# Layer-0 attention: new order of the per-slot steps, with matching ACT and DVE schedules and batched layer-norm statistics

A Trainium2 kernel in raw Bass, reviewed for correctness before it was run.

## The reference

~~~python
import numpy as np
import jax
import jax.numpy as jnp
def _softmax(x, axis=-1):
    return jax.nn.softmax(x, axis=axis)
def _gelu(x):
    return jax.nn.gelu(x, approximate=True)
def _silu(x):
    return jax.nn.silu(x)
def _sigmoid(x):
    return jax.nn.sigmoid(x)
def _layernorm(x, axis=-1, eps=1e-05):
    m = jnp.mean(x, axis=axis, keepdims=True)
    v = jnp.var(x, axis=axis, keepdims=True)
    return (x - m) / jnp.sqrt(v + eps)
def _scatter_add(tgt, idx, src, axis=0):
    return tgt.at[idx].add(src)
def _segment_sum(src, seg, n):
    return jax.ops.segment_sum(src, seg, n)
kernel_name = 'mk_xattn_ffn_d2_seqx_r4_8c0225'
def setup_inputs(seed: int=0):
    np.random.seed(seed)
    _w = jnp.asarray
    def _rec_inputs():
        import jax
        import jax.numpy as jnp
        _rk = jax.random.key(seed)
        x = 7.22e-05 + 1 * jax.random.normal(jax.random.fold_in(_rk, 1), (8, 256, 512), jnp.float32)
        _lenS = 256 - jax.random.randint(jax.random.fold_in(_rk, 7), (8,), 0, max(1, 256 // 4) + 1, jnp.int32)
        _lenS2 = 256 - jax.random.randint(jax.random.fold_in(_rk, 8), (8,), 0, max(1, 256 // 4) + 1, jnp.int32)
        _ctx_512P = jax.random.normal(jax.random.fold_in(_rk, 11), (8, 16, 128), jnp.float32)
        _ctx_512c = jax.random.dirichlet(jax.random.fold_in(_rk, 511), 0.3 * jnp.ones((16,), jnp.float32), (8, 256))
        _ctx_512t = jnp.einsum('bsk,bkd->bsd', _ctx_512c, _ctx_512P)
        _ctx_512t = _ctx_512t * jax.lax.rsqrt(jnp.mean(jnp.square(_ctx_512t)) + 1e-12) * 0.953939
        ctx_512 = -0.000514642 + 1.00011 * (_ctx_512t + 0.3 * jax.random.normal(jax.random.fold_in(_rk, 611), (8, 256, 128), jnp.float32))
        return (x, ctx_512)
    x, ctx_512 = _rec_inputs()
    def _L0_xattn_setup():
        import jax, jax.numpy as jnp
        import numpy as np
        B, S, H, NH, L = (2, 512, 512, 16, 128)
        HD = H // NH
        key = jax.random.key(seed)
        k1, k2, k3, k4, k5 = jax.random.split(key, 5)
        scale = 0.02
        return {'q': jax.random.normal(k1, (B, S, H), dtype=jnp.float32), 'latent_kv': jax.random.normal(k2, (B, S, L), dtype=jnp.float32), 'Wq': jax.random.normal(k3, (H, H), dtype=jnp.float32) * scale, 'Wkv_expand': jax.random.normal(k4, (2 * H, L), dtype=jnp.float32) * scale, 'Wout': jax.random.normal(k5, (H, H), dtype=jnp.float32) * scale}
    _L0_xattn_all = _L0_xattn_setup()
    _L0_xattn_in = {k: v for k, v in _L0_xattn_all.items() if k in ('Wq', 'Wkv_expand', 'Wout')}
    del _L0_xattn_all
    def _L0_ffn_setup():
        import jax, jax.numpy as jnp
        import numpy as np
        D_MODEL = 512
        D_FF = 2048
        def _act_quant(x):
            scale = 127.0 / jnp.clip(jnp.max(jnp.abs(x), axis=-1, keepdims=True), 1e-05)
            xq = jnp.clip(jnp.round(x * scale), -128.0, 127.0) / scale
            return x + jax.lax.stop_gradient(xq - x)
        def _weight_quant(w):
            scale = 1.0 / jnp.clip(jnp.mean(jnp.abs(w)), 1e-05)
            wq = jnp.clip(jnp.round(w * scale), -1.0, 1.0) / scale
            return w + jax.lax.stop_gradient(wq - w)
        def _bitlinear(x, w):
            return jnp.einsum('bsd,fd->bsf', _act_quant(x), _weight_quant(w))
        key = jax.random.key(seed)
        k_x, k_w1, k_w2 = jax.random.split(key, 3)
        x = jax.random.normal(k_x, (4, 1024, D_MODEL), dtype=jnp.float32)
        W1 = jax.random.normal(k_w1, (D_FF, D_MODEL), dtype=jnp.float32) / np.sqrt(D_MODEL)
        W2 = jax.random.normal(k_w2, (D_MODEL, D_FF), dtype=jnp.float32) / np.sqrt(D_FF)
        return {'x': x, 'W1': W1, 'W2': W2}
    _L0_ffn_all = _L0_ffn_setup()
    _L0_ffn_in = {k: v for k, v in _L0_ffn_all.items() if k in ('W1', 'W2')}
    del _L0_ffn_all
    def _L1_xattn_setup():
        import jax, jax.numpy as jnp
        import numpy as np
        B, S, L = (2, 256, 256)
        DIM_Q, H, K, D_C, D_CQ, R = (512, 16, 128, 128, 384, 64)
        def _rope_tables(seq_len, dim, dtype):
            inv_freq = 1.0 / 10000.0 ** (jnp.arange(0, dim, 2, dtype=dtype) / dim)
            t = jnp.arange(seq_len, dtype=dtype)
            freqs = t[:, None] * inv_freq[None, :]
            sin = jnp.repeat(jnp.sin(freqs), 2, axis=-1)
            cos = jnp.repeat(jnp.cos(freqs), 2, axis=-1)
            return (sin, cos)
        def _rotate_half(x):
            h = x.shape[-1] // 2
            return jnp.concatenate([-x[..., h:], x[..., :h]], axis=-1)
        key = jax.random.key(seed)
        ks = jax.random.split(key, 8)
        s_in = 1.0 / np.sqrt(DIM_Q)
        s_k = 1.0 / np.sqrt(K)
        s_cq = 1.0 / np.sqrt(D_CQ)
        s_c = 1.0 / np.sqrt(D_C)
        return {'hidden_q': jax.random.normal(ks[0], (B, S, DIM_Q), jnp.float32), 'kv_c': jax.random.normal(ks[1], (B, L, D_C), jnp.float32), 'Wq': jax.random.normal(ks[2], (H * K, DIM_Q), jnp.float32) * s_in, 'w_kc_q': jax.random.normal(ks[3], (H, K, D_CQ), jnp.float32) * s_k, 'w_kc_kv': jax.random.normal(ks[4], (H, K, D_C), jnp.float32) * s_k, 'W_qr': jax.random.normal(ks[5], (H, D_CQ, R), jnp.float32) * s_cq / np.sqrt(R), 'W_kr': jax.random.normal(ks[6], (H, D_C, R), jnp.float32) * s_c, 'Wo': jax.random.normal(ks[7], (DIM_Q, H * K), jnp.float32) * s_k}
    _L1_xattn_all = _L1_xattn_setup()
    _L1_xattn_in = {k: v for k, v in _L1_xattn_all.items() if k in ('Wq', 'w_kc_q', 'w_kc_kv', 'W_qr', 'W_kr', 'Wo')}
    del _L1_xattn_all
    def _L1_ffn_setup():
        import jax, jax.numpy as jnp
        import numpy as np
        H = 512
        E = 8
        K = 2
        I = 16
        key = jax.random.key(seed)
        k1, k2, k3, k4 = jax.random.split(key, 4)
        B, T = (2, 1024)
        x = jax.random.normal(k1, (B, T, H), dtype=jnp.float32)
        router_w = jax.random.normal(k2, (E, H), dtype=jnp.float32) / np.sqrt(H)
        down_w = jax.random.normal(k3, (E, I, H), dtype=jnp.float32) / np.sqrt(H)
        up_w = jax.random.normal(k4, (E, H, I), dtype=jnp.float32) / np.sqrt(I)
        return {'x': x, 'router_w': router_w, 'down_w': down_w, 'up_w': up_w}
    _L1_ffn_all = _L1_ffn_setup()
    _L1_ffn_in = {k: v for k, v in _L1_ffn_all.items() if k in ('router_w', 'down_w', 'up_w')}
    del _L1_ffn_all
    return {'x': x, 'ctx_512': ctx_512, 'L0_xattn_Wq': _L0_xattn_in['Wq'], 'L0_xattn_Wkv_expand': _L0_xattn_in['Wkv_expand'], 'L0_xattn_Wout': _L0_xattn_in['Wout'], 'L0_ffn_W1': _L0_ffn_in['W1'], 'L0_ffn_W2': _L0_ffn_in['W2'], 'L1_xattn_Wq': _L1_xattn_in['Wq'], 'L1_xattn_w_kc_q': _L1_xattn_in['w_kc_q'], 'L1_xattn_w_kc_kv': _L1_xattn_in['w_kc_kv'], 'L1_xattn_W_qr': _L1_xattn_in['W_qr'], 'L1_xattn_W_kr': _L1_xattn_in['W_kr'], 'L1_xattn_Wo': _L1_xattn_in['Wo'], 'L1_ffn_router_w': _L1_ffn_in['router_w'], 'L1_ffn_down_w': _L1_ffn_in['down_w'], 'L1_ffn_up_w': _L1_ffn_in['up_w']}
def reference(x, ctx_512, L0_xattn_Wq, L0_xattn_Wkv_expand, L0_xattn_Wout, L0_ffn_W1, L0_ffn_W2, L1_xattn_Wq, L1_xattn_w_kc_q, L1_xattn_w_kc_kv, L1_xattn_W_qr, L1_xattn_W_kr, L1_xattn_Wo, L1_ffn_router_w, L1_ffn_down_w, L1_ffn_up_w):
    import jax
    import jax.numpy as jnp
    def _L0_xattn_ref(q, latent_kv, Wq, Wkv_expand, Wout):
        import jax, jax.numpy as jnp
        import numpy as np
        B, S, H, NH, L = (2, 512, 512, 16, 128)
        HD = H // NH
        b, sq, _ = q.shape
        sk = latent_kv.shape[1]
        qp = q @ Wq.T
        kv = latent_kv @ Wkv_expand.T
        k, v = jnp.split(kv, 2, axis=-1)
        qh = qp.reshape(b, sq, NH, HD).transpose(0, 2, 1, 3)
        kh = k.reshape(b, sk, NH, HD).transpose(0, 2, 1, 3)
        vh = v.reshape(b, sk, NH, HD).transpose(0, 2, 1, 3)
        inv_sqrt_d = 1.0 / jnp.sqrt(jnp.float32(HD))
        scores = jnp.einsum('bhqd,bhkd->bhqk', qh, kh) * inv_sqrt_d
        causal = jnp.tril(jnp.ones((sq, sk), dtype=bool))
        scores = jnp.where(causal, scores, jnp.finfo(scores.dtype).min)
        attn = jax.nn.softmax(scores, axis=-1)
        out = jnp.einsum('bhqk,bhkd->bhqd', attn, vh)
        out = out.transpose(0, 2, 1, 3).reshape(b, sq, H)
        return out @ Wout.T
    def _L0_ffn_ref(x, W1, W2):
        import jax, jax.numpy as jnp
        import numpy as np
        D_MODEL = 512
        D_FF = 2048
        def _act_quant(x):
            scale = 127.0 / jnp.clip(jnp.max(jnp.abs(x), axis=-1, keepdims=True), 1e-05)
            xq = jnp.clip(jnp.round(x * scale), -128.0, 127.0) / scale
            return x + jax.lax.stop_gradient(xq - x)
        def _weight_quant(w):
            scale = 1.0 / jnp.clip(jnp.mean(jnp.abs(w)), 1e-05)
            wq = jnp.clip(jnp.round(w * scale), -1.0, 1.0) / scale
            return w + jax.lax.stop_gradient(wq - w)
        def _bitlinear(x, w):
            return jnp.einsum('bsd,fd->bsf', _act_quant(x), _weight_quant(w))
        h = jax.nn.silu(_bitlinear(x, W1))
        return _bitlinear(h, W2)
    def _L1_xattn_ref(hidden_q, kv_c, Wq, w_kc_q, w_kc_kv, W_qr, W_kr, Wo):
        import jax, jax.numpy as jnp
        import numpy as np
        B, S, L = (2, 256, 256)
        DIM_Q, H, K, D_C, D_CQ, R = (512, 16, 128, 128, 384, 64)
        def _rope_tables(seq_len, dim, dtype):
            inv_freq = 1.0 / 10000.0 ** (jnp.arange(0, dim, 2, dtype=dtype) / dim)
            t = jnp.arange(seq_len, dtype=dtype)
            freqs = t[:, None] * inv_freq[None, :]
            sin = jnp.repeat(jnp.sin(freqs), 2, axis=-1)
            cos = jnp.repeat(jnp.cos(freqs), 2, axis=-1)
            return (sin, cos)
        def _rotate_half(x):
            h = x.shape[-1] // 2
            return jnp.concatenate([-x[..., h:], x[..., :h]], axis=-1)
        b, s, _ = hidden_q.shape
        l = kv_c.shape[1]
        q_hk = (hidden_q @ Wq.T).reshape(b, s, H, K)
        q_big = jnp.einsum('bshk,hkq->bshq', q_hk, w_kc_q)
        sin, cos = _rope_tables(l, D_C, kv_c.dtype)
        kv_rope = kv_c * cos[None] + _rotate_half(kv_c) * sin[None]
        q_r = jnp.einsum('bshq,hqr->bhsr', q_big, W_qr)
        k_r = jnp.einsum('bld,hdr->bhlr', kv_rope, W_kr)
        scores = jnp.einsum('bhsr,bhlr->bhsl', q_r, k_r)
        attn = jax.nn.softmax(scores, axis=-1)
        ctx_c = jnp.einsum('bhsl,bld->bhsd', attn, kv_rope)
        ctx_lat = jnp.einsum('bhsd,hkd->bshk', ctx_c, w_kc_kv)
        out = ctx_lat.reshape(b, s, H * K) @ Wo.T
        return out
    def _L1_ffn_ref(x, router_w, down_w, up_w):
        import jax, jax.numpy as jnp
        import numpy as np
        H = 512
        E = 8
        K = 2
        I = 16
        logits = jnp.einsum('bth,eh->bte', x, router_w)
        weights = jax.nn.softmax(logits, axis=-1)
        top_w, top_idx = jax.lax.top_k(weights, K)
        topk_mask = jnp.sum(jax.nn.one_hot(top_idx, E, dtype=x.dtype), axis=-2)
        gate = weights * topk_mask
        h = jnp.einsum('bth,eih->beti', x, down_w)
        a = jax.nn.silu(h)
        expert_out = jnp.einsum('beti,ehi->beth', a, up_w)
        out = jnp.einsum('beth,bte->bth', expert_out, gate)
        return out
    x = x + _L0_xattn_ref(_layernorm(x, axis=-1), ctx_512, L0_xattn_Wq, L0_xattn_Wkv_expand, L0_xattn_Wout)
    x = x + _L0_ffn_ref(_layernorm(x, axis=-1), L0_ffn_W1, L0_ffn_W2)
    x = x + _L1_xattn_ref(_layernorm(x, axis=-1), ctx_512, L1_xattn_Wq, L1_xattn_w_kc_q, L1_xattn_w_kc_kv, L1_xattn_W_qr, L1_xattn_W_kr, L1_xattn_Wo)
    x = x + _L1_ffn_ref(_layernorm(x, axis=-1), L1_ffn_router_w, L1_ffn_down_w, L1_ffn_up_w)
    return x
_drawn_inputs = setup_inputs
def setup_inputs(seed=0):
    import zlib
    import numpy as np
    out = dict(_drawn_inputs(seed))
    spreads = {}
    factors = {'L0_xattn_Wq': 26.167}
    for name, (base, spread) in spreads.items():
        noise = np.random.default_rng([zlib.crc32(name.encode()), seed]).standard_normal(out[name].shape)
        drawn = base * np.exp(spread * noise) if base else spread * noise
        out[name] = jnp.asarray(drawn.astype(out[name].dtype))
    for name, factor in factors.items():
        out[name] = (out[name] * factor).astype(out[name].dtype)
    return out
~~~

## The kernel before

This version passed the check below.

Parts that the change does not touch are left out, as marked.

~~~python
from contextlib import ExitStack
import concourse.bass as bass
from concourse import mybir
F32 = mybir.dt.float32
F32R = mybir.dt.float32r
BF16 = mybir.dt.bfloat16
U32 = mybir.dt.uint32
ALU = mybir.AluOpType
ACT = mybir.ActivationFunctionType
AX = mybir.AxisListType
P = 128
B, S, D = 8, 256, 512
TPB = S // P
TILES = B * TPB
DC = D // P
CTX = 128
DMA = 16
EPS = 1e-5
H0, HD0 = 16, 32
GROUPS = H0 // 4
F = 2048
FC = F // P
MAGIC = 1.5 * 2.0 ** 23
H1, R1 = 16, 64
PAIRS = H1 // 2
E, EI = 8, 16
def products(pe, out, pairs, start=True, stop=True):
    last = None
    for n, (lh, ll, rh, rl) in enumerate(pairs):
        pe.matmul(out, ll, rh, start=start and n == 0, stop=False)
        pe.matmul(out, lh, rl, start=False, stop=False)
        last = pe.matmul(out, lh, rh, start=False, stop=stop and n == len(pairs) - 1)
    return last
def f32(ap):
    return ap.bitcast(F32)
class Memory:
# ... lines 37 to 43 left out
    def sb(self, name, shape, dt=F32):
        return self.stack.enter_context(self.nc.sbuf_tensor(f"{self.phase}_{name}", shape, dt))
    def ps(self, name, shape, dt=F32):
        return self.stack.enter_context(self.nc.psum_tensor(f"{self.phase}_{name}", shape, dt))
    def sem(self, name):
        return self.stack.enter_context(self.nc.semaphore(f"{self.phase}_{name}"))
    def block(self):
        return self.nc.Block()
class Store:
    UNIT = 4 * 1024
    def __init__(self, nc, memory, units):
        self.nc, self.offset = nc, -(-nc.sbuf_base // 32) * 32
        memory.sb("store", [P, units * self.UNIT // 4])
    def place(self, name, start, shape, dt=F32):
        return self.nc.alloc_sbuf_tensor_at(name, shape, dt, offset=self.offset + start * self.UNIT)[:]
def tile_stats(dve, x_tile, stats, mean_var):
    dve.bn_stats(stats, x_tile)
    dve.drain()
    return dve.bn_aggr(mean_var, stats)
def inverse_deviations(nc, phase, mv, rstd):
    with Memory(nc, phase) as m:
        var = m.sb("var", [P, TILES])
        dev = m.sb("dev", [P, TILES])
        sq = m.sb("sq", [P, TILES])
        var_ready, dev_ready = m.sem("var_ready"), m.sem("dev_ready")
        with m.block() as block:
            @block.vector
            def _(dve):
                dve.tensor_scalar(var[:, :], mv[:, :, 1], EPS, None, ALU.add).then_inc(var_ready, 1)
                dve.wait_ge(dev_ready, 1)
                dve.reciprocal(rstd[:, :], dev[:, :])
                dve.drain()
                dve.tensor_tensor(sq[:, :], rstd[:, :], rstd[:, :], ALU.mult)
                dve.drain()
                dve.tensor_tensor(sq[:, :], sq[:, :], var[:, :], ALU.mult)
                dve.drain()
                dve.tensor_scalar(sq[:, :], sq[:, :], -0.5, 1.5, ALU.mult, ALU.add)
                dve.drain()
                dve.tensor_tensor(rstd[:, :], rstd[:, :], sq[:, :], ALU.mult)
            @block.scalar
            def _(act):
                act.wait_ge(var_ready, 1)
                act.activation(dev[:, :], var[:, :], ACT.Sqrt).then_inc(dev_ready, 1)
SLOTS0 = [["T3'", "proj0", "proj1", "pv3'"],
          ["T0", "proj2", "out0'", "out1'", "pv0"],
          ["T1", "proj3", "v0", "v1", "pv1"],
          ["T2", "lnt0", "lnt1", "pv2"]]
BEGIN0 = ["lnt0", "lnt1", "proj0", "proj1", "proj2", "proj3", "v0", "v1", "lnt0", "lnt1"]
END0 = ["T3'", "pv3'", "out0'", "out1'"]
SPLIT0 = ("lnt", "proj", "pv")
def kind_of(step):
    return step.rstrip("'0123")
def slots_of(is_first=False, prepares=True, turns=True):
    left_out = ([x for slot in SLOTS0 for x in slot if "'" in x] if is_first else []) + (
        [] if prepares else ["proj0", "proj1", "proj2", "proj3", "v0", "v1"]) + ([] if turns else ["lnt0", "lnt1"])
    return [[x for x in slot if x not in left_out] for slot in SLOTS0]
class Numbering:
    def __init__(self):
        full = [x for slot in slots_of() for x in slot if x[0] != "T"]
        first = [x for slot in slots_of(is_first=True) for x in slot if x[0] != "T"]
        self.per = len(full)
        self.per_hi = sum(kind_of(x) in SPLIT0 for x in full)
        self.at0 = len(BEGIN0) - (self.per - len(first))
        self.hi0 = sum(kind_of(x) in SPLIT0 for x in BEGIN0) - (
            self.per_hi - sum(kind_of(x) in SPLIT0 for x in first))
    def begin(self, b, slots, skipped=0, skipped_hi=0):
        out = {}
        n, hi = self.at0 - skipped, self.hi0 - skipped_hi
        if isinstance(b, int) and b == 0:
            n, hi = len(BEGIN0), sum(kind_of(x) in SPLIT0 for x in BEGIN0)
        for slot in slots:
            for x in slot:
                if x[0] == "T":
                    continue
                out[x] = (b * self.per + n, b * self.per_hi + hi, n % 2 if self.per % 2 == 0 else None)
                n += 1
                hi += kind_of(x) in SPLIT0
        return out
def layer0_attention(nc, io, X, mv, rstd, ident, identb, store, w1_raw, w1_in):
    with Memory(nc, "a") as m:
        wq_h, wq_l, wo_h, wo_l = (store.place(name, at, [P, DC, D], F32R)
                                  for name, at in (("wq0_h", 8), ("wq0_l", 10), ("wo0_h", 14), ("wo0_l", 16)))
        wkv_h, wkv_l = store.place("wkv0_h", 12, [P, 2 * D], F32R), store.place("wkv0_l", 13, [P, 2 * D], F32R)
        maskb = m.sb("maskb", [P, P], BF16)
        with Memory(nc, "aw") as w:
# ... lines 129 to 135 left out
            XG = 4
            with w.block() as block:
# ... lines 138 to 159 left out
                def _(dve):
# ... lines 161 to 167 left out
                    for t in range(TILES):
                        dve.bn_aggr(mv[:, t, :], stats[:, t, :])
        inverse_deviations(nc, "as", mv, rstd)
        y = store.place("y0", 26, [P, TPB, D])
        yT_h, yT_l = m.sb("yT_h", [P, DC, S], F32R), m.sb("yT_l", [P, DC, S], F32R)
# ... lines 173 to 182 left out
        c_h, c_l = m.sb("c_h", [P, 4, S], F32R), m.sb("c_l", [P, 4, S], F32R)
        stats, new_mv = m.sb("stats", [P, TPB, 6]), m.sb("new_mv", [P, TPB, 2])
        s_q0, s_q1 = m.ps("s_q0", [P, 4, P]), m.ps("s_q1", [P, 4, S])
        t_k0, t_k1 = m.ps("t_k0", [P, 4, S]), m.ps("t_k1", [P, 4, P])
# ... lines 187 to 191 left out
        scored, maxed, exped, normed = m.sem("scored"), m.sem("maxed"), m.sem("exped"), m.sem("normed")
        turned, evac_act, evac_dve = m.sem("turned"), m.sem("evac_act"), m.sem("evac_dve")
        SCALE = float(HD0) ** -0.5
        numbers = Numbering()
# ... lines 196 to 198 left out
        L = B - 1
# ... lines 200 to 202 left out
        def all_batches(eng, begin, slots, end):
# ... lines 204 to 211 left out
            n, hi = max(v[0] for v in at.values()) + 1, max(v[1] for v in at.values()) + 1
            end({"pv3'": (n, hi, n % 2), "out0'": (n + 1, None, (n + 1) % 2), "out1'": (n + 2, None, n % 2)})
        with m.block() as block:
            @block.sync
            def _(sp):
                def load_context(nb):
                    if not isinstance(nb, int) or nb > 0:
                        sp.wait_ge(ctx_split, nb)
                    sp.dma_start(ctx_raw[:, :], io["ctxT"][:, bass.ts(nb, S)]).then_inc(ctx_in, DMA)
                def stack(b, n_proj3, is_begin=False):
                    sp.wait_ge(work_free, n_proj3 + 1)
# ... lines 223 to 230 left out
                def begin():
                    load_context(0)
                    stack(0, in_begin["proj3", 0][0], True)
                    load_context(1)
                def slots(b, steps, at):
                    if "lnt0" in at:
                        load_context(b + 2)
                    if "proj3" in at:
                        stack(b, at["proj3"][0])
                all_batches(sp, begin, slots, lambda at: None)
            @block.tensor
            def _(pe):
                def scores(b, i):
                    slot = b * 4 + i
                    pe.wait_ge(stacked[i], (b + 1) * 6 * DMA)
                    if not isinstance(slot, int) or slot > 0:
                        pe.wait_ge(exped, 2 * slot - 1)
                    for h in range(4):
                        pe.matmul(s_q0[:, h, :], q_stack[:, i, h, 0:P], k_stack[:, i, h, 0:P], start=True, stop=False)
                        last = pe.matmul(s_q0[:, h, :], identb[:, :], maskb[:, :], start=False, stop=True)
                    last.then_inc(scored, 1)
                    if not isinstance(slot, int) or slot > 0:
                        pe.wait_ge(exped, 2 * slot)
                    for h in range(4):
# ... lines 255 to 257 left out
                def transpose_probs(slot, i):
                    pe.wait_ge(normed, slot + 1)
                    if not isinstance(slot, int) or slot > 0:
                        pe.wait_ge(evac_act, slot)
                        pe.wait_ge(evac_dve, slot)
                    p0 = probs[i % 2][:, 0:4 * P].rearrange("p (h k) -> p h k", h=4)
                    p1 = probs[i % 2][:, 4 * P:12 * P].rearrange("p (h k) -> p h k", h=4)
                    for h in range(4):
                        pe.transpose(t_k0[:, h, 0:P], p0[:, h, :], ident[:, :])
                        last = pe.transpose(t_k0[:, h, P:S], p1[:, h, 0:P], ident[:, :])
                    last.then_inc(turned, 1)
                    for h in range(4):
                        last = pe.transpose(t_k1[:, h, :], p1[:, h, P:S], ident[:, :])
                    last.then_inc(turned, 1)
                def piece(step, n, bank, slot, nb, ready):
                    kind, i = kind_of(step), int(step.strip("'")[-1])
                    out = work[bank]
                    if not isinstance(n, int) or n >= 2:
                        pe.wait_ge(work_free, n - 1)
                    if kind == "lnt":
                        pe.wait_ge(y_ready, nb * TPB + i + 1)
                        for c in range(DC):
                            last = pe.transpose(out[:, c * P:(c + 1) * P], y[:, i, c * P:(c + 1) * P], ident[:, :])
                    elif kind == "proj":
                        if i == 0:
                            pe.wait_ge(work_free, ready)
                            pe.wait_ge(ctx_split, nb + 1)
                        cols = slice(i * P, (i + 1) * P)
                        products(pe, out[:, 0:S], [(wq_h[:, c, cols], wq_l[:, c, cols], yT_h[:, c, :], yT_l[:, c, :])
# ... lines 287 to 291 left out
                    elif kind == "pv":
                        pe.wait_ge(evac_act, slot + 1)
                        if i == 0:
                            pe.wait_ge(v_moved, nb)
                        for h in range(4):
                            head = slice((4 * h + i) * HD0, (4 * h + i + 1) * HD0)
# ... lines 298 to 313 left out
                def begin():
                    for n, x in enumerate(BEGIN0):
                        piece(x, n, n % 2, None, n // 8, in_begin["lnt1", 0][0] + 1)
                def slots(b, steps, at):
                    for i, slot_steps in enumerate(steps):
                        scores(b, i)
                        for x in slot_steps:
                            slot = b * 4 + i - 1
                            if x[0] == "T":
                                transpose_probs(slot, (i - 1) % 4)
                                continue
                            if kind_of(x) == "proj":
                                nb = b + 1
                                ready = in_begin["lnt1", 1][0] + 1 if isinstance(b, int) and b == 0 else (
                                    next(iter(at.values()))[0] - 1)
                            elif kind_of(x) == "lnt":
                                nb, ready = b + 2, None
                            elif kind_of(x) == "out":
                                nb, ready = b - 1, at["pv3'"][0] + 1
                            else:
                                nb, ready = b + 1, None
                            piece(x, at[x][0], at[x][2], slot, nb, ready)
                def end(at):
                    transpose_probs(B * 4 - 1, 3)
                    for x in at:
                        piece(x, at[x][0], at[x][2], B * 4 - 1, B, at["pv3'"][0] + 1)
                all_batches(pe, begin, slots, end)
            @block.scalar
            def _(act):
                act.dma_start(w1_raw, io["w1"].rearrange("(c p) n -> p c n", p=P)).then_inc(w1_in, DMA)
                def split_context(nb, n_v1):
                    act.wait_ge(ctx_in, (nb + 1) * DMA)
                    if n_v1 is not None:
                        act.wait_ge(worked, n_v1 + 1)
                    act.activation(cT_h[:, :], ctx_raw[:, :], ACT.Copy).then_inc(ctx_hi, 1)
                def exponentials(slot, i, part):
                    act.wait_ge(maxed, 2 * slot + part + 1)
                    if part == 0 and (not isinstance(slot, int) or slot >= 2):
                        act.wait_ge(turned, 2 * slot - 2)
                    src, width = ((s_q0, P), (s_q1, S))[part]
                    for h in range(4):
                        at = part * 4 * P + h * width
                        m_at = part * 4 + h
                        last = act.activation(probs[i % 2][:, at:at + width], src[:, h, :], ACT.Exp,
                                              bias=neg_max[:, m_at:m_at + 1], scale=SCALE,
                                              accum_out=sums[:, m_at:m_at + 1])
                    last.then_inc(exped, 1)
                def copy_probs(slot):
                    act.wait_ge(turned, 2 * slot + 1)
                    act.activation(pT[:, :, 0:S], t_k0[:, :, :], ACT.Copy).then_inc(evac_act, 1)
                def split(step, n, bank, nb):
                    kind, i, out = kind_of(step), int(step.strip("'")[-1]), work[bank]
                    act.wait_ge(worked, n + 1)
                    if kind == "lnt":
                        hi = act.activation(yT_h[:, :, i * P:(i + 1) * P], out[:, :].rearrange("p (c t) -> p c t", c=DC),
                                            ACT.Copy)
                    elif kind == "proj":
                        if i == 0 and nb is not None:
                            for s in stacked:
                                act.wait_ge(s, nb * 6 * DMA)
                        hi = act.activation(qk_h[:, :, i, :], out[:, :].rearrange("p (a t) -> p a t", a=2), ACT.Copy)
                    else:
                        hi = act.activation(c_h[:, i, :], out[:, 0:S], ACT.Copy)
                    hi.then_inc(work_hi, 1)
                def move_values(nb):
                    act.wait_ge(v_ready, 2 * (nb + 1))
                    act.activation(V[:], next_V[:], ACT.Copy).then_inc(v_moved, 1)
                def begin():
                    split_context(0, None)
                    for n, x in enumerate(BEGIN0):
                        if n == 8:
                            split_context(1, in_begin["v1", 0][0])
                        if kind_of(x) in SPLIT0:
                            split(x, n, n % 2, None)
                def slots(b, steps, at):
                    for i, slot_steps in enumerate(steps):
                        slot = b * 4 + i
                        todo = [x for x in slot_steps if kind_of(x) in SPLIT0]
                        exponentials(slot, i, 0)
                        if slot_steps[0][0] == "T":
                            copy_probs(slot - 1)
                        for x in todo[:1]:
                            split(x, at[x][0], at[x][2], b + 1)
                        exponentials(slot, i, 1)
                        for x in todo[1:]:
                            split(x, at[x][0], at[x][2], b + 1)
                        if i == 0:
                            move_values(b)
                        if i == 3 and "lnt0" in at:
                            split_context(b + 2, at["v1"][0])
                def end(at):
                    copy_probs(B * 4 - 1)
                    split("pv3'", at["pv3'"][0], at["pv3'"][2], None)
                all_batches(act, begin, slots, end)
            @block.vector
            def _(dve):
                def normalise_y(nb):
                    for t in range(TPB):
                        tile = nb * TPB + t
                        dve.tensor_scalar(y[:, t, :], X[:, bass.ds(tile, 1), :].rearrange("p a d -> p (a d)"),
                                          mv[:, bass.ds(tile, 1), 0:1].rearrange("p a d -> p (a d)"),
                                          rstd[:, bass.ds(tile, 1)], ALU.subtract, ALU.mult).then_inc(y_ready, 1)
                def split_context(nb):
                    dve.wait_ge(ctx_hi, nb + 1)
                    dve.tensor_tensor(cT_l[:, :], ctx_raw[:, :], f32(cT_h[:, :]), ALU.subtract).then_inc(ctx_split, 1)
                def maxima(slot):
                    for part, src in enumerate((s_q0, s_q1)):
                        cols = neg_max[:, 4 * part:4 * part + 4]
                        dve.wait_ge(scored, 2 * slot + part + 1)
                        dve.tensor_reduce(cols, src[:, :, :], AX.X, ALU.max, negate=True)
                        dve.drain()
                        dve.tensor_scalar(cols, cols, SCALE, None, ALU.mult).then_inc(maxed, 1)
                def normalise(slot, i):
                    dve.wait_ge(exped, 2 * slot + 2)
                    dve.reciprocal(inv[:, :], sums[:, :])
                    dve.drain()
                    p0 = probs[i % 2][:, 0:4 * P].rearrange("p (h k) -> p h k", h=4)
                    p1 = probs[i % 2][:, 4 * P:12 * P].rearrange("p (h k) -> p h k", h=4)
                    for h in range(4):
                        dve.tensor_scalar(p0[:, h, :], p0[:, h, :], inv[:, h:h + 1], None, ALU.mult)
                    for h in range(4):
                        last = dve.tensor_scalar(p1[:, h, :], p1[:, h, :], inv[:, 4 + h:5 + h], None, ALU.mult)
                    last.then_inc(normed, 1)
                def copy_probs(slot):
                    dve.wait_ge(turned, 2 * slot + 2)
                    dve.tensor_copy(pT[:, :, S:S + P], t_k1[:, :, :]).then_inc(evac_dve, 1)
                def piece(step, n, n_hi, bank, nb):
                    kind, i, out = kind_of(step), int(step.strip("'")[-1]), work[bank]
                    if kind in SPLIT0:
                        dve.wait_ge(work_hi, n_hi + 1)
                        if kind == "lnt":
                            hi = yT_h[:, :, i * P:(i + 1) * P]
                            lo, src = yT_l[:, :, i * P:(i + 1) * P], out[:, :].rearrange("p (c t) -> p c t", c=DC)
                        elif kind == "proj":
                            hi, lo = qk_h[:, :, i, :], qk_l[:, :, i, :]
                            src = out[:, :].rearrange("p (a t) -> p a t", a=2)
                        else:
                            hi, lo, src = c_h[:, i, :], c_l[:, i, :], out[:, 0:S]
                        dve.tensor_tensor(lo, src, f32(hi), ALU.subtract).then_inc(work_free, 1)
                        return
                    dve.wait_ge(worked, n + 1)
                    if kind == "v":
                        if i == 0 and nb is not None:
                            dve.wait_ge(v_moved, nb)
                        dve.tensor_copy(next_V[:, i, :], out[:, :]).then_inc(work_free, 1)
                        dve.drain().then_inc(v_ready, 1)
                    else:
                        tile = nb * TPB + i
                        xt = X[:, bass.ds(tile, 1), :].rearrange("p a d -> p (a d)")
                        dve.tensor_tensor(xt, xt, out[:, :], ALU.add).then_inc(work_free, 1)
                        dve.drain()
                        dve.bn_stats(stats[:, i, :], xt)
                        dve.drain()
                        dve.bn_aggr(new_mv[:, i, :], stats[:, i, :])
                        dve.drain()
                        dve.tensor_copy(mv[:, bass.ds(tile, 1), :].rearrange("p a d -> p (a d)"), new_mv[:, i, :])
                def begin():
                    normalise_y(0)
                    split_context(0)
                    for n, x in enumerate(BEGIN0):
                        if n == 2:
                            normalise_y(1)
                        if n == 8:
                            split_context(1)
                        piece(x, n, in_begin[x, n // 8][1], n % 2, None)
                def slots(b, steps, at):
                    for i, slot_steps in enumerate(steps):
                        slot = b * 4 + i
                        maxima(slot)
                        if slot_steps[0][0] == "T":
                            copy_probs(slot - 1)
                        rest = [x for x in slot_steps if x[0] != "T"]
                        early = rest[:1] if len(rest) > 1 else []
                        for x in early:
                            piece(x, *at[x], b - 1 if "'" in x else b + 1)
                        normalise(slot, i)
                        for x in rest[len(early):]:
                            piece(x, *at[x], b - 1 if "'" in x else b + 1)
                        if i == 2 and "lnt0" in at:
                            normalise_y(b + 2)
                        if i == 3 and "lnt0" in at:
                            split_context(b + 2)
                def end(at):
                    copy_probs(B * 4 - 1)
                    for x in at:
                        piece(x, *at[x], B - 1)
                all_batches(dve, begin, slots, end)
def quantise_weights(nc, io, w1_raw, w2_raw, w1, w2, mean, w1_in):
    CH = 4
    with Memory(nc, "bw") as w:
        raw, dst = ([a.rearrange("p c n -> p (c n)").rearrange("p (c n) -> p c n", c=CH) for a in pair]
                    for pair in ((w1_raw, w2_raw), (w1, w2)))
        part, total = w.sb("part", [P, 2, CH]), w.sb("total", [P, 2])
        ones, scale = w.sb("ones", [P, P]), w.sb("scale", [P, 2])
        all_sums = w.ps("all_sums", [P, 2])
        w2_in, ones_ready = w.sem("w2_in"), w.sem("ones_ready")
        act_summed, summed, crossed, rounded = w.sem("act_summed"), w.sem("summed"), w.sem("crossed"), w.sem("rounded")
        with w.block() as block:
            @block.sync
            def _(sp):
                for c in range(CH):
                    sp.dma_start(w2_raw[:, c * FC // CH:(c + 1) * FC // CH, :],
                                 io["w2"].rearrange("(k c p) n -> k p c n", p=P, k=CH)[c]).then_inc(w2_in, DMA)
            @block.gpsimd
            def _(pool):
                pool.memset(ones[:, :], 1.0).then_inc(ones_ready, 1)
            def arrived(eng, i):
                if i == 0:
                    eng.wait_ge(w1_in, DMA)
                else:
                    eng.wait_ge(w2_in, CH * DMA)
            @block.tensor
            def _(pe):
                pe.wait_ge(ones_ready, 1)
                for i in range(2):
                    pe.wait_ge(summed, i + 1)
                    pe.matmul(all_sums[:, i:i + 1], ones[:, :], total[:, i:i + 1], start=True, stop=True).then_inc(crossed, 1)
            @block.vector
            def _(dve):
                def sums(i):
                    arrived(dve, i)
                    for c in range(CH // 2):
                        dve.tensor_reduce(part[:, i, c:c + 1], raw[i][:, c, :], AX.X, ALU.add, apply_absolute_value=True)
# ... lines 537 to 560 left out
def layer0_feed_forward(nc, io, X, mv, rstd, ident, identb, store, w1_raw, w1_in, ahead, ahead_in):
    with Memory(nc, "b") as m:
# ... lines 563 to 565 left out
        quantise_weights(nc, io, w1_raw, w2_raw, w1, w2, mean, w1_in)
        inverse_deviations(nc, "bs", mv, rstd)
        y, yr = m.sb("y", [P, D]), m.sb("yr", [P, D])
        xq = [m.sb(f"xq{i}", [P, D], BF16) for i in range(2)]
# ... lines 570 to 574 left out
        amax, unit, q_scale = m.sb("amax", [P, 2]), m.sb("unit", [P, 2]), m.sb("q_scale", [P, 2])
        stats, new_mv = m.sb("stats", [P, 6]), m.sb("new_mv", [P, 2])
        up = m.ps("up", [P, F])
        xT = m.ps("xT", [P, DC, P], BF16)
# ... lines 579 to 584 left out
        HALF = FC // 2
# ... lines 586 to 593 left out
        def has(t, ahead):
            return t is None or 0 <= t + ahead < TILES
        def after(eng, sem, n):
            if not isinstance(n, int) or n > 0:
                eng.wait_ge(sem, n)
        with m.block() as block:
# ... lines 600 to 665 left out
            def _(dve):
# ... lines 667 to 671 left out
                def add_output(t, par):
                    dve.wait_ge(downed, t + 1)
                    xt = X[:, bass.ds(t, 1), :].rearrange("p a d -> p (a d)")
                    dve.scalar_tensor_tensor(xt, down[:, :], s2[:, par:par + 1], xt, ALU.mult, ALU.add
                                             ).then_inc(added, 1)
                def scale_hidden(t, par):
# ... lines 678 to 681 left out
                def quantise_tokens(t, par):
                    after(dve, x_turned, t - 1)
                    dve.tensor_scalar(y[:, :], X[:, bass.ds(t, 1), :].rearrange("p a d -> p (a d)"),
                                      mv[:, bass.ds(t, 1), 0:1].rearrange("p a d -> p (a d)"),
                                      rstd[:, bass.ds(t, 1)], ALU.subtract, ALU.mult)
                    dve.drain()
                    dve.tensor_reduce(amax[:, 0:1], y[:, :], AX.X, ALU.max, apply_absolute_value=True)
# ... lines 689 to 694 left out
                def quantise_hidden(t):
                    dve.wait_ge(h_rounded, t + 1)
                    after(dve, h_turned, 2 * t)
                    dve.tensor_scalar(hq[:, :], hr[:, :], -MAGIC, 127.0, ALU.add, ALU.min).then_inc(h_quant, 1)
                def new_stats(t):
                    xt = X[:, bass.ds(t, 1), :].rearrange("p a d -> p (a d)")
                    tile_stats(dve, xt, stats[:, :], new_mv[:, :])
                    dve.drain()
                    dve.tensor_copy(mv[:, bass.ds(t, 1), :].rearrange("p a d -> p (a d)"), new_mv[:, :])
                def step(t, par, at):
                    if has(at, -1):
# ... lines 706 to 710 left out
                    if has(at, 1):
                        quantise_hidden(t + 1)
                    else:
                        dve.drain()
                    if has(at, -1):
                        new_stats(t - 1)
                all_steps(dve, step)
                add_output(TILES - 1, (TILES - 1) % 2)
                dve.drain()
                new_stats(TILES - 1)
def score_weights(nc, io, A_h, A_l, ahead, ahead_in, wo, wo_in):
    with Memory(nc, "cw") as w:
# ... lines 723 to 726 left out
        HB = D // R1
# ... lines 728 to 801 left out
def layer1_attention(nc, io, X, mv, rstd, ident, store, ahead, ahead_in):
    with Memory(nc, "c") as m:
# ... lines 804 to 808 left out
        value_weights(nc, io, kr_h, kr_l, VO_h, VO_l, ahead[3], wo, wo_in)
        inverse_deviations(nc, "cs", mv, rstd)
        table = m.sb("table", [P, 4, S])
        ctx_raw = m.sb("ctx_raw", [P, 4, S])
# ... lines 813 to 821 left out
        c_h, c_l = m.sb("c_h", [P, 2 * S], F32R), m.sb("c_l", [P, 2 * S], F32R)
        stats, new_mv = m.sb("stats", [P, TPB, 6]), m.sb("new_mv", [P, TPB, 2])
        score = [m.ps(f"score{i}", [P, 2, S]) for i in range(2)]
        turn = [m.ps(f"turn{i}", [P, 2 * S]) for i in range(2)]
# ... lines 826 to 831 left out
        scored, maxed, exped, normed = m.sem("scored"), m.sem("maxed"), m.sem("exped"), m.sem("normed")
        turned, turn_hi, turn_lo = m.sem("turned"), m.sem("turn_hi"), m.sem("turn_lo")
        outed, added = m.sem("outed"), m.sem("added")
        LASTP = PAIRS - 1
# ... lines 836 to 853 left out
        with m.block() as block:
# ... lines 855 to 882 left out
            def _(pe):
# ... lines 884 to 906 left out
                def transpose_probs(s, p):
                    pe.wait_ge(normed, s + 1)
                    for k in range(2):
                        if not first(s):
                            pe.wait_ge(turn_lo, 2 * s - 1 + k)
                        for hq in range(4):
                            last = pe.transpose(turn[k][:, hq * P:(hq + 1) * P], probs[p % 2][:, hq, k * P:(k + 1) * P], ident[:, :])
                        last.then_inc(turned, 1)
                def attend(s, par, n):
                    pe.wait_ge(b_free, n)
# ... lines 917 to 970 left out
            def _(act):
# ... lines 972 to 982 left out
                def split_probs(s):
                    for k in range(2):
                        act.wait_ge(turned, 2 * s + k + 1)
                        act.activation(pT_h[:, k, :], turn[k][:, :], ACT.Copy).then_inc(turn_hi, 1)
                def exponentials(s, p):
                    if not isinstance(s, int) or s >= 2:
                        act.wait_ge(turned, 2 * s - 2)
                    for h in range(2):
                        act.wait_ge(maxed, 2 * s + h + 1)
# ... lines 992 to 1016 left out
            def _(dve):
                def normalise_y(b):
                    for t in range(TPB):
                        tile = b * TPB + t
                        dve.tensor_scalar(y[:, t, :], X[:, bass.ds(tile, 1), :].rearrange("p a d -> p (a d)"),
                                          mv[:, bass.ds(tile, 1), 0:1].rearrange("p a d -> p (a d)"),
                                          rstd[:, bass.ds(tile, 1)], ALU.subtract, ALU.mult).then_inc(y_ready, 1)
                def split_y(t, n):
                    bank, hi, free = ((bank_a, a_hi, a_free), (bank_b, b_hi, b_free))[t]
# ... lines 1026 to 1051 left out
                def add_output(b):
                    for t in range(TPB):
                        tile = b * TPB + t
                        xt = X[:, bass.ds(tile, 1), :].rearrange("p a d -> p (a d)")
                        dve.wait_ge(outed, b * TPB + t + 1)
                        dve.tensor_tensor(xt, xt, acc[t][:, :], ALU.add).then_inc(added, 1)
                        dve.drain()
                        tile_stats(dve, xt, stats[:, t, :], new_mv[:, t, :])
# ... lines 1060 to 1087 left out
def layer1_experts(nc, io, out_dram, X, mv, rstd, ident):
    G = E * EI
    GE = G + E
    with Memory(nc, "d") as m:
# ... lines 1092 to 1142 left out
        with m.block() as block:
            @block.sync
            def _(sp):
                dst = out_dram.rearrange("(t p) d -> p t d", p=P)
                with sp.Fori(0, B) as b:
                    sp.wait_ge(added, b * TPB + TPB)
                    sp.dma_start(dst[:, bass.ds(b * TPB, TPB), :], X[:, bass.ds(b * TPB, TPB), :]).then_inc(stored, DMA)
                sp.wait_ge(stored, B * DMA)
            @block.tensor
            def _(pe):
                def step(b, par, at):
# ... lines 1154 to 1160 left out
                    if has(at, 2):
                        pe.wait_ge(y_ready, b + 3)
                        for t in range(TPB):
                            for c in range(DC):
                                last = pe.transpose(turn[:, t, c, :], y[:, t, c * P:(c + 1) * P], ident[:, :])
                        last.then_inc(turned, 1)
                    if has(at, -1):
                        pe.wait_ge(g_lo, b)
# ... lines 1169 to 1181 left out
            def _(act):
                def step(b, par, at):
                    if has(at, 2):
                        act.wait_ge(turned, b + 3)
                        act.activation(yT_h[:], turn[:], ACT.Copy).then_inc(y_hi, 1)
                    if has(at, 0):
# ... lines 1188 to 1198 left out
            def _(dve):
# ... lines 1200 to 1235 left out
                def step(b, par, at):
# ... lines 1237 to 1249 left out
                    if has(at, -1):
                        dve.wait_ge(upped, b)
                        for t in range(TPB):
                            xt = X[:, bass.ds((b - 1) * TPB + t, 1), :].rearrange("p a d -> p (a d)")
                            dve.tensor_tensor(xt, xt, up[:, t, :], ALU.add).then_inc(added, 1)
                all_steps(dve, step)
def program(nc, io, out, until=9):
    with Memory(nc, "g") as g:
        X = g.sb("x", [P, TILES, D])
# ... lines 1259 to 1281 left out
def arrays(x, ctx_512, L0_xattn_Wq, L0_xattn_Wkv_expand, L0_xattn_Wout, L0_ffn_W1, L0_ffn_W2, L1_xattn_Wq, L1_xattn_w_kc_q,
# ... lines 1283 to 1297 left out
    return {
# ... lines 1299 to 1317 left out
        "iota": np.tile(np.arange(E, dtype=np.float32), (P, 1)),
    }
def kernel(**inputs):
# ... lines 1321 to 1325 left out
    io = {n: nc.dram_tensor(f"in_{n}", a.shape, mybir.dt.from_np(a.dtype), kind="ExternalInput").ap()
          for n, a in placed.items()}
    out = nc.dram_tensor("out", (B * S, D), F32, kind="ExternalOutput").ap()
# ... lines 1329 to 1332 left out
~~~

## The change

The change reorders the work pieces of the four slots of a layer-0 attention batch. In the full slot list TensorE then has an independent piece to run before each probability transpose, rather than waiting on the softmax at the head of a slot. ScalarE runs both halves of the exponentials first, and VectorE normalises straight after the maxima, so the softmax chain is shorter. The layer-norm statistics of the two finished output tiles are gathered once per batch in `new_stats`, which saves drains and small copies.

~~~diff
--- before.py
+++ after.py
@@ -83,12 +83,12 @@
             @block.scalar
             def _(act):
                 act.wait_ge(var_ready, 1)
                 act.activation(dev[:, :], var[:, :], ACT.Sqrt).then_inc(dev_ready, 1)
-SLOTS0 = [["T3'", "proj0", "proj1", "pv3'"],
-          ["T0", "proj2", "out0'", "out1'", "pv0"],
-          ["T1", "proj3", "v0", "v1", "pv1"],
-          ["T2", "lnt0", "lnt1", "pv2"]]
+SLOTS0 = [["proj0", "T3'", "proj1", "pv3'"],
+          ["proj2", "T0", "proj3", "pv0", "out0'"],
+          ["out1'", "T1", "v0", "v1", "pv1"],
+          ["lnt0", "T2", "lnt1", "pv2"]]
 BEGIN0 = ["lnt0", "lnt1", "proj0", "proj1", "proj2", "proj3", "v0", "v1", "lnt0", "lnt1"]
 END0 = ["T3'", "pv3'", "out0'", "out1'"]
 SPLIT0 = ("lnt", "proj", "pv")
 def kind_of(step):
@@ -388,15 +388,17 @@
                 def slots(b, steps, at):
                     for i, slot_steps in enumerate(steps):
                         slot = b * 4 + i
                         todo = [x for x in slot_steps if kind_of(x) in SPLIT0]
+                        turned = any(x[0] == "T" for x in slot_steps)
+                        early = [x for x in todo if not turned or slot_steps.index(x) == 0]
                         exponentials(slot, i, 0)
-                        if slot_steps[0][0] == "T":
+                        exponentials(slot, i, 1)
+                        for x in early:
+                            split(x, at[x][0], at[x][2], b + 1)
+                        if turned:
                             copy_probs(slot - 1)
-                        for x in todo[:1]:
-                            split(x, at[x][0], at[x][2], b + 1)
-                        exponentials(slot, i, 1)
-                        for x in todo[1:]:
+                        for x in todo[len(early):]:
                             split(x, at[x][0], at[x][2], b + 1)
                         if i == 0:
                             move_values(b)
                         if i == 3 and "lnt0" in at:
@@ -460,14 +462,17 @@
                     else:
                         tile = nb * TPB + i
                         xt = X[:, bass.ds(tile, 1), :].rearrange("p a d -> p (a d)")
                         dve.tensor_tensor(xt, xt, out[:, :], ALU.add).then_inc(work_free, 1)
-                        dve.drain()
+                def new_stats(nb):
+                    for i in range(TPB):
+                        xt = X[:, bass.ds(nb * TPB + i, 1), :].rearrange("p a d -> p (a d)")
                         dve.bn_stats(stats[:, i, :], xt)
-                        dve.drain()
+                    dve.drain()
+                    for i in range(TPB):
                         dve.bn_aggr(new_mv[:, i, :], stats[:, i, :])
-                        dve.drain()
-                        dve.tensor_copy(mv[:, bass.ds(tile, 1), :].rearrange("p a d -> p (a d)"), new_mv[:, i, :])
+                    dve.drain()
+                    dve.tensor_copy(mv[:, bass.ds(nb * TPB, TPB), :], new_mv[:, :, :])
                 def begin():
                     normalise_y(0)
                     split_context(0)
                     for n, x in enumerate(BEGIN0):
@@ -479,25 +484,26 @@
                 def slots(b, steps, at):
                     for i, slot_steps in enumerate(steps):
                         slot = b * 4 + i
                         maxima(slot)
-                        if slot_steps[0][0] == "T":
-                            copy_probs(slot - 1)
-                        rest = [x for x in slot_steps if x[0] != "T"]
-                        early = rest[:1] if len(rest) > 1 else []
-                        for x in early:
-                            piece(x, *at[x], b - 1 if "'" in x else b + 1)
                         normalise(slot, i)
-                        for x in rest[len(early):]:
-                            piece(x, *at[x], b - 1 if "'" in x else b + 1)
+                        for x in slot_steps:
+                            if x[0] == "T":
+                                copy_probs(slot - 1)
+                            else:
+                                piece(x, *at[x], b - 1 if "'" in x else b + 1)
+                        if i == 3 and any("'" in x for x in at):
+                            new_stats(b - 1)
                         if i == 2 and "lnt0" in at:
                             normalise_y(b + 2)
                         if i == 3 and "lnt0" in at:
                             split_context(b + 2)
                 def end(at):
                     copy_probs(B * 4 - 1)
                     for x in at:
                         piece(x, *at[x], B - 1)
+                    dve.drain()
+                    new_stats(B - 1)
                 all_batches(dve, begin, slots, end)
 def quantise_weights(nc, io, w1_raw, w2_raw, w1, w2, mean, w1_in):
     CH = 4
     with Memory(nc, "bw") as w:
~~~

## The check

The check is the build for the chip, then a run in the instruction-level simulator with its race detector on. The run must end, and the outputs must be finite and agree with the reference within bounds. The ways it can end:

A. it passes
B. a data race: two accesses to the same memory (SBUF, PSUM or DRAM) that nothing orders, a PSUM bank conflict among them
C. a semaphore race: a wait that different increments can meet, or an increment or clear that is not ordered with a wait and can change what the wait sees
D. deadlock or hang: instructions wait on each other for ever, whether the build finds the cycle, the simulator stops, or the run times out
E. NaN or inf turns up in an output or on the way
F. wrong values: finite, but they differ from the reference by more than the check allows
G. a read of memory that was never written or still holds another tile's data, or an access out of bounds
H. the build refuses the kernel: no space, an operand or instruction that the hardware rules do not allow, or a check of the builder such as low-precision accumulation
I. the chip stops the program with an error

## The review, before the run

**Numbering.** The full slot list still has 14 pieces, 10 of them split. The first batch has 11, so `at0` = 10 − 3 = 7 and `hi0` = 7. Batch 1 starts at 21 and batch 2 at 35. Its pieces are proj0 21, proj1 22, pv3' 23, proj2 24, proj3 25, pv0 26, out0' 27, out1' 28, v0 29, v1 30, pv1 31, lnt0 32, lnt1 33, pv2 34. PE, ACT and DVE all walk this order, so `worked`, `work_hi` and `work_free` counts agree. The parity banks hold because `per` is even.

**c_h / c_l (least trust).** These are single buffers, `m.sb("c_h", [P, 4, S], F32R)`, indexed only by the pv number.
- ACT writes `c_h[:, i, :]` and DVE writes `c_l[:, i, :]` when they split pv i.
- The out pieces of the previous batch contract over the four groups. Part of that branch is not shown, but `wo_h` is `[P, DC, D]` with DC = 4, and out waits for pv3'.
- The old slot 1 ran out0', out1', pv0. The split of pv0 waited for a `worked` count that PE reached only after both outs.
- The new order is `["proj2", "T0", "proj3", "pv0", "out0'"]`, with out1' in the next slot. pv0 of batch b now precedes both readers of batch b−1's group 0.

In batch 1, ACT waits for `worked` ≥ 27 (pv0 finished) and then overwrites `c_h[:, 0, :]`. DVE follows on `c_l[:, 0, :]` after `work_hi`.

PE goes straight on to out0'. It waits for `work_free` ≥ 26, which covers pieces 0 to 25, and for `at["pv3'"][0] + 1` = 24. Neither count includes pv0, whose release is the 27th increment. Nothing therefore orders PE's reads of group 0 against the ACT and DVE writes. No wait in the pv branch of `split` or `piece` holds the write back.

out1' waits for `work_free` ≥ 27, exactly pv0's release. It is ordered, but it reads batch 1's heads 0, 4, 8 and 12 in place of batch 0's. Its values would be wrong even without a detector. The same happens in every batch from 1 to 7. Batch 0 has no primed pieces, and the tail has no pv0.

**V / next_V.** `move_values(b)` still follows the split of pv3', the last reader of the old V. pv0 waits for `v_moved` ≥ b+1. Safe.

**yT.** lnt1 is still two pieces before the next proj0, so `next(iter(at.values()))[0] - 1` covers it. The lnt splits come after all proj reads. Safe.

**Context.** v1 still follows all proj pieces, so the wait in `split_context` covers every reader of cT. Safe.

**q_stack / k_stack.** proj3 moves a slot earlier. The stacking waits are not shown, but old proj3 already preceded the group 3 scores, so some wait on scores must exist. Small doubt.

**Softmax buffers.** `exponentials` still waits for `turned` ≥ 2·slot − 2 before reusing `probs`. `sums` and `neg_max` keep their order through `maxed` and `exped`. T still precedes pv within a slot, so pT is safe.

**Deadlock.** ACT's two exponentials need only DVE's `maxima` and transposes from the preceding PE slot. `normalise` needs only those exponentials. In each slot the engines then follow PE's order. No cycle found.

**Name `turned` in ACT's `slots`.** It is local to that function. `exponentials` and `copy_probs` still see the semaphore.

**new_stats.** The `maxima` drain in slot 3 separates out1's add from `bn_stats`, and `end` adds its own drain. Drains separate `bn_stats`, `bn_aggr` and the copy. The copy is [P, 2, 2] on both sides, and every batch is covered once. Safe.

The race on group 0 of c_h and c_l appears in batch 1, before any output can be compared.

A 2%, B 86%, C 1%, D 2%, E 0.5%, F 7%, G 0.5%, H 0.5%, I 0.5%.

Forecast: B.

## The result

The version failed with a data race.

~~~text
RaceCondition: Single-core race (core 0)
READ(a_c_h) without proper synchronization with prior op WRITE(a_c_h) which is Activation instruction #90, but this READ is only synchronized with Activation instructions through #89.
Prior Instruction I-1783 : ACT Activation wait:S[a_worked]>=R[Activation_tmp_1780] out=[dt.float32r@a_c_h_set:[[1024, 128], [1, 256]]] in=[dt.float32@a_work0_set:[[512, 128], [1, 256]], 0, 1, 0] func=ActivationFunctionType.Copy  update:S[a_work_hi]++1
Current Instruction I-877 :  PE Matmult out=[dt.float32@a_work1_set:[[512, 128], [1, 512]]] in=[dt.float32r@wo0_l_57_set:[[2048, 128], [1, 512]], dt.float32r@a_c_h_set:[[1024, 128], [1, 128]]] start_tensor_calc=False stop_tensor_calc=False tile_size=(128, 128) tile_position=(0, 0) 
~~~

## The repair

A later version passed the same check. Against the failing version:

~~~diff
--- before.py
+++ after.py
@@ -79,20 +79,20 @@
                 dve.drain()
                 dve.tensor_scalar(sq[:, :], sq[:, :], -0.5, 1.5, ALU.mult, ALU.add)
                 dve.drain()
                 dve.tensor_tensor(rstd[:, :], rstd[:, :], sq[:, :], ALU.mult)
             @block.scalar
             def _(act):
                 act.wait_ge(var_ready, 1)
                 act.activation(dev[:, :], var[:, :], ACT.Sqrt).then_inc(dev_ready, 1)
 SLOTS0 = [["proj0", "T3'", "proj1", "pv3'"],
-          ["proj2", "T0", "proj3", "pv0", "out0'"],
-          ["out1'", "T1", "v0", "v1", "pv1"],
+          ["proj2", "T0", "out0'", "out1'", "pv0"],
+          ["proj3", "T1", "v0", "v1", "pv1"],
           ["lnt0", "T2", "lnt1", "pv2"]]
 BEGIN0 = ["lnt0", "lnt1", "proj0", "proj1", "proj2", "proj3", "v0", "v1", "lnt0", "lnt1"]
 END0 = ["T3'", "pv3'", "out0'", "out1'"]
 SPLIT0 = ("lnt", "proj", "pv")
 def kind_of(step):
     return step.rstrip("'0123")
 def slots_of(is_first=False, prepares=True, turns=True):
     left_out = ([x for slot in SLOTS0 for x in slot if "'" in x] if is_first else []) + (
         [] if prepares else ["proj0", "proj1", "proj2", "proj3", "v0", "v1"]) + ([] if turns else ["lnt0", "lnt1"])
~~~

## Why

**The fault.** `c_h` and `c_l` have one copy each: `m.sb("c_h", [P, 4, S], F32R)`. They are indexed by the pv number and not by batch. The split of pv0 for the current batch writes group 0, while out0' and out1' of the previous batch still have to read all four groups.

The lines that break the order are in `SLOTS0`:

`["proj2", "T0", "proj3", "pv0", "out0'"],`
`["out1'", "T1", "v0", "v1", "pv1"],`

They place pv0 before both readers of the old group 0.

**The arithmetic.** In batch 1 the numbers are pv3' 23, proj2 24, proj3 25, pv0 26, out0' 27, out1' 28.
- ACT writes pv0 after `act.wait_ge(worked, n + 1)`, that is `worked` ≥ 27. This says only that PE has finished pv0.
- PE starts out0' after `pe.wait_ge(work_free, n - 1)`, that is `work_free` ≥ 26, which covers pieces 0 to 25. The other count, handed to it as `ready`, is `at["pv3'"][0] + 1`, that is 24 (the out branch that uses it is left out of the print). Neither covers pv0.

**The message.** In slot 1 ACT runs the exponentials, the split of proj2, `copy_probs`, the split of proj3 and the split of pv0. `work_free` ≥ 26 includes proj3's release, which DVE gives after ACT's split of proj3. PE is therefore ordered after ACT only up to that split. The next ACT instruction is the write of pv0. This matches "only synchronized with Activation instructions through #89" against a write that is #90.

The banks match too. Piece 26 is even, so ACT reads `a_work0`; piece 27 is odd, so PE writes `a_work1`. The reading matmul takes `wo0_l` and `c_h` with `start_tensor_calc=False`, which is the second product in `products`, `pe.matmul(out, lh, rl, start=False, stop=False)`.

**Beyond the race.** out1' waits for `work_free` ≥ 27. The 27th increment is pv0's own release, so out1' is ordered after the overwrite and reads the wrong batch's group 0. Adding a wait for that release before out0' would remove this race but leave wrong values (not run).

**The repair.** Slot 1 becomes `["proj2", "T0", "out0'", "out1'", "pv0"]`. The batch 1 numbers are then proj2 24, out0' 25, out1' 26, pv0 27. ACT's split of pv0 waits for `worked` ≥ 28, which PE reaches only after both outs, and DVE's write of `c_l` follows through `work_hi`. Both readers finish before group 0 is replaced, so the repair cures the fault and does not merely silence the check. out0' still waits for `work_free` ≥ 24, which includes pv3'.

Moving proj3 to the head of slot 2 is not what removes this race. Keeping proj3 in slot 1, ahead of the outs, would give the same order between outs and pv0 (not run). The repair diff leaves the new ACT and DVE schedules and `new_stats` as they were, and that version passed.

**Not settled.** The message prints no column offset and no loop trip. The group follows from the banks and the ACT order. The total of 90 cannot be counted out, because parts of the earlier code are left out. Whether proj3 in slot 1 had a separate fault is also open, since the run stopped at this report.

## On a chip

Yes. The Trainium skill's page "Trainium Architecture — The Big Picture" says that engines run in parallel, are ordered only by semaphores, and that unsynchronised access to the same memory is a real hazard, so out0' could read old, new or mixed values of group 0. By the code's own waits, out1' would read the new batch's group 0 every time, which gives wrong values in `X`; neither was run on a chip.

## The review in hindsight

The review was right in both letter and cause. The deciding step was to treat `c_h` as a single buffer shared by two batches and to compare the new order with the old one: "pv0 of batch b now precedes both readers of batch b−1's group 0." It then put numbers on the waits, 26 and 24 against the 27th increment, and these agree with the tool's "through #89" against #90.

It also saw that out1' is ordered yet reads the wrong data, which shows that the fault lies in the piece order and not in one missing wait.

Its small doubt about proj3 moving a slot earlier was neither confirmed nor refuted. The repair moves proj3 back to slot 2, but the message concerns only `a_c_h`. Naming batch 1 as the place was sound reasoning from the code; the tool text itself gives no trip.

## What to carry to other kernels

When the steps of a software pipeline are reordered, list every single-copy buffer that carries data from one trip to the next, and check that its last reader of the old trip still stands before its first writer of the new one. A counting semaphore released in piece order covers only pieces numbered below the wait, so recompute each wait with the new numbers. If a later reader waits past the overwrite, it is ordered and still wrong; one more wait before that reader does not help, and the order has to change or each trip needs its own copy of the data.
